# A change to a kernel

A Trainium2 kernel in raw Bass. Each change is traced through the code before it is run; then its result is given, and at the end why.

## The inputs

From the reference program:

~~~python
kernel_name = 'mk_audio_tower_d1_tok_audfeat512_r4_32d3b5'
~~~

The reference program's inputs, by name, type and shape:

~~~text
x: float32 [128, 256, 128]
L0_tok_W: float32 [1, 128]
L0_tok_b: float32 [1]
L0_attn_W_Q: float32 [128, 128]
L0_attn_W_K: float32 [128, 128]
L0_attn_W_V: float32 [128, 128]
L0_attn_W_G: float32 [128, 128]
L0_attn_W_O: float32 [128, 128]
L0_attn_gn_weight: float32 [128]
L0_attn_gn_bias: float32 [128]
L0_ffn_Wg: float32 [128, 8]
L0_ffn_W1: float32 [8, 128, 512]
L0_ffn_b1: float32 [8, 512]
L0_ffn_W2: float32 [8, 512, 128]
L0_ffn_b2: float32 [8, 128]
L0_ffn_ln_g: float32 [128]
L0_ffn_ln_b: float32 [128]
L0_ffn_out_g: float32 [128]
L0_ffn_out_b: float32 [128]
~~~

## The kernel

This version passes the check below. Parts that the changes do not touch are left out, as marked.

~~~python
from contextlib import ExitStack
import numpy as np
import concourse.bass as bass
from concourse import mybir
ALU = mybir.AluOpType
ACT = mybir.ActivationFunctionType
# ... lines 7 to 12 stand in the diff
BLOCK, TOPK = 128, 16
ROWS = B * S // BLOCK
HALVES = ROWS // P
T = S // BLOCK * TOPK
TILES = B * T // P
GT = 4
GN = GT * P
G = TILES // GT
HEADS, DH = 8, 16
# ... lines 22 to 27 stand in the diff
RING = 5
C_MASK, C_ID = 0, HEADS * P
C_PAR = C_ID + P
C_ROW8 = C_PAR + 2
# ... lines 32 to 39 stand in the diff
    s, t = p[:, None], p[None, :]
    seen = (s // T == t // T) & (t >= s)
    for h in range(HEADS):
        gamma = 1.0 - 2.0 ** (-5.0 - h)
        c[:, C_MASK + h * P:C_MASK + (h + 1) * P] = np.where(seen, gamma ** np.maximum(t - s, 0), 0.0)
    c[:, C_ID:C_ID + P] = np.eye(P)
    c[:, C_PAR] = DH ** -0.5 * (p // DH % 2 == 0)
    c[:, C_PAR + 1] = DH ** -0.5 * (p // DH % 2 == 1)
    c[:, C_ROW8:C_ROW8 + 8] = p[:, None] % 8 == np.arange(8)
# ... lines 49 to 63 stand in the diff
        def ps(name, shape):
            return ctx.enter_context(nc.psum_tensor(name, shape, F32))
        def sem(name):
            return ctx.enter_context(nc.semaphore(name))
        cst = sb("cst", [P, C_ALL])
        decay = cst[:, C_MASK:C_MASK + HEADS * P].rearrange("p (j n) -> p j n", j=4)
        ident = cst[:, C_ID:C_ID + P]
        tokw = sb("tokw", [P, D])
        tokb = sb("tokb", [P, 1])
        wq_s, wk_s, wo_s = sb("wq_s", [P, D]), sb("wk_s", [P, D]), sb("wo_s", [P, D])
        wvg = sb("wvg", [P, 2, D])
        vmean = sb("vmean", [P, HEADS])
        gnw, gnb = sb("gnw", [P, D]), sb("gnb", [P, D])
# ... lines 77 to 85 stand in the diff
        score2 = sb("score2", [P, BLOCK])
        best = sb("best", [P, TOPK])
        besti = sb("besti", [P, TOPK], U32)
# ... lines 89 to 91 left out
        hsel = sb("hsel", [P, TILES, D])
        stats = sb("stats", [P, 2, GT, 6])
        meanvar = sb("meanvar", [P, GT, 2])
        meanvar2 = sb("meanvar2", [P, GT, 2])
# ... lines 96 to 98 left out
        ln = sb("ln", [P, GT, D])
# ... lines 100 to 103 left out
        gts = sb("gts", [P, GT, D])
        retT = sb("retT", [P, GT, P])
        prob = sb("prob", [P, GT, HEADS, P])
# ... lines 107 to 111 left out
        gate = sb("gate", [P, GT, D])
        normed = sb("normed", [P, GT, D])
        normw = sb("normw", [P, GT, D])
        pre = sb("pre", [P, GT, D])
        th = sb("th", [P, GT, D])
        act_s = sb("act_s", [P, GT, D])
# ... lines 118 to 146 stand in the diff
        ps_ret, ps_a, ps_b, ps_c = bank
        s_cst, s_x0, s_w = sem("s_cst"), sem("s_tokw"), sem("s_weights")
        s_x = [sem(f"s_xchunk{i}") for i in range(RING)]
        s_score = sem("s_score")
        s_top = sem("s_top")
# ... lines 152 to 155 left out
        s_prep = sem("s_prep")
        s_b1t, s_b1 = sem("s_b1t"), sem("s_b1")
# ... lines 158 to 160 left out
        s_qc, s_kc, s_vc, s_gc = (sem(n) for n in ("s_qc", "s_kc", "s_vc", "s_gc"))
        s_sc, s_prob, s_ret, s_retc, s_tret = (sem(n) for n in ("s_sc", "s_prob", "s_ret", "s_retc", "s_tret"))
        s_sq, s_gvar, s_grs = sem("s_sq"), sem("s_gvar"), sem("s_grs")
        s_gate, s_norm, s_normw, s_pre = sem("s_gate"), sem("s_norm"), sem("s_normw"), sem("s_pre")
        s_th, s_act, s_tz, s_zT, s_wo = (sem(n) for n in ("s_th", "s_act", "s_tz", "s_zT", "s_wo"))
        s_stat2, s_rs2, s_nm2, s_xhat, s_hn2 = (sem(n) for n in ("s_stat2", "s_rs2", "s_nm2", "s_xhat", "s_hn2"))
# ... lines 167 to 176 stand in the diff
        down = [pscore[:, i].rearrange("p a b -> p (a b)") for i in range(2)]
        block = ctx.enter_context(nc.Block())
        def chunks_of(half, owner):
            return [half * NCH + k for k in range(NCH) if (k % 3 == 2 or k == 0) == bool(owner)]
        def here(p):
            return not isinstance(p, int) or 0 <= p < G
        def mix_schedule(eng, step):
            for i in range(-2, 3):
                step(i)
            with eng.Fori(3, G - 2) as i:
# ... lines 187 to 192 stand in the diff
                if c in mine:
                    eng.wait_ge(s_used, mine.index(c) + 1)
        def scored(eng, half):
            for owner, s_used in enumerate((s_score, s_scoreA)):
                eng.wait_ge(s_used, sum(len(chunks_of(h, owner)) for h in range(half + 1)))
        @block.sync
        def _(sp):
            sp.dma_start(tokw[:, :], tok_w[0].partition_broadcast(P)).then_inc(s_x0, 16)
            sp.dma_start(tokb[:, :], tok_b.partition_broadcast(P)).then_inc(s_x0, 16)
            for c in range(HALVES * NCH):
                half, k = c // NCH, c % NCH
                if c >= RING:
                    used_up(sp, c - RING)
                sp.dma_start(xring[:, c % RING, :], x_chunks[half * P:(half + 1) * P, k, :]).then_inc(s_x[c % RING], 16)
                if c == 3:
                    sp.dma_start(cst[:, :], consts).then_inc(s_cst, 16)
            sp.wait_ge(s_w0, 6)
# ... lines 210 to 224 stand in the diff
            nc.gpsimd.memset(halves[:, :], -0.5).then_inc(s_half, 1)
            pool.wait_ge(s_half, 1)
            def power(dst, base):
                return nc.gpsimd.tensor_tensor(dst, base, halves[:, 0:base.shape[1]], ALU.pow)
            def products(half):
                for c in chunks_of(half, 1):
                    pool.wait_ge(s_x[c % RING], 16 * (c // RING + 1))
                    rows = xring[:, c % RING, :].rearrange("p (t d) -> p t d", d=D)
                    nc.gpsimd.tensor_tensor(rows, rows, tokw[:, :].unsqueeze(1).to_broadcast([P, CH, D]),
                                            ALU.mult).then_inc(s_prod, 1)
            def gather(g):
                for t in range(g * GT, (g + 1) * GT):
# ... lines 237 to 242 stand in the diff
                        pool.wait_ge(s_pre, i - 1)
                    pool.wait_ge(s_gc, i)
                    nc.gpsimd.tensor_tensor(gate[:, :, :], gts[:, :, :],
                                            gnb[:, :].unsqueeze(1).to_broadcast([P, GT, D]), ALU.add).then_inc(s_gate, 1)
                if isinstance(i, int) and i == 2:
                    pool.wait_ge(s_index, 2)
                    for g in range(G // 2, G):
                        gather(g)
                if here(i - 2):
                    pool.wait_ge(s_stat2, (i - 2) * 2 + 2)
                    power(rstd2[:, :], var2[:, :]).then_inc(s_rs2, 1)
                    power(rstd3[:, :], var3[:, :]).then_inc(s_rs2, 1)
                if here(i - 1):
                    pool.wait_ge(s_gvar, i)
                    power(grstd[:, :], gvar2[:, :]).then_inc(s_grs, 1)
                    pool.wait_ge(s_norm, i)
                    nc.gpsimd.tensor_tensor(normw[:, :, :], normed[:, :, :],
# ... lines 260 to 269 stand in the diff
            for g in range(G // 2):
# ... lines 271 to 279 stand in the diff
                     (gnw[:, :], gn_w.partition_broadcast(P)), (gnb[:, :], gn_b.partition_broadcast(P)),
                     (outg[:, :], out_g.partition_broadcast(P)), (outb[:, :], out_b.partition_broadcast(P)),
                     (lng[:, :], ln_g.unsqueeze(1)), (lnb[:, :], ln_b.unsqueeze(1)),
                     (b1_rows[:, :], b1.rearrange("e (c p) -> (e c) p", p=P)), (b2_s[:, :, :], b2.unsqueeze(0))]
# ... lines 284 to 288 left out
            def sums(half):
                for c in chunks_of(half, 1):
                    act.wait_ge(s_prod, [n for h in range(HALVES) for n in chunks_of(h, 1)].index(c) + 1)
                    for t in range(CH):
                        row = xring[:, c % RING, t * D:(t + 1) * D]
# ... lines 294 to 296 left out
            def step(i):
# ... lines 298 to 320 left out
                if here(i + 1):
                    act.wait_ge(s_t1, i + 2)
                    nc.scalar.activation(lnT[:, :], ps_b[:, :], ACT.Copy).then_inc(s_lnT, 1)
                if here(i - 2):
# ... lines 325 to 330 stand in the diff
                    last.then_inc(s_xhat, 1)
                    for j in range(GT):
# ... lines 333 to 340 stand in the diff
                    nc.scalar.activation(kT[:, :], ps_b[:, :], ACT.Copy).then_inc(s_kc, 1)
                    act.wait_ge(s_q, i + 2)
                    for odd in range(2):
                        nc.scalar.activation(qeo[:, :, odd, :], ps_c[:, :].rearrange("p (t n) -> p t n", t=GT), ACT.Copy,
                                             scale=cst[:, C_PAR + odd:C_PAR + odd + 1]).then_inc(s_qc, 1)
# ... lines 346 to 348 left out
                if here(i + 2):
# ... lines 350 to 352 left out
                    for j in range(GT):
                        last = nc.scalar.activation(ln[:, j, :], hsel_g(i + 2, j), ACT.Identity,
                                                    scale=rstd1[:, j:j + 1], bias=nm1[:, j:j + 1])
# ... lines 356 to 359 left out
            sums(1)
# ... lines 361 to 376 stand in the diff
            wv_heads = wvg[:, 0, :].rearrange("p (h d) -> p h d", h=HEADS)
            nc.vector.tensor_reduce(vmean[:, :], wv_heads, AX_X, ALU.add).then_inc(s_w0, 1)
            dve.wait_ge(s_w0, 1)
            nc.vector.scalar_tensor_tensor(out=wv_heads, in0=vmean[:, :].unsqueeze(2).to_broadcast([P, HEADS, DH]),
# ... lines 381 to 388 left out
            nc.vector.tensor_tensor(b2rest2[:, :, :], b2rest[:, :, :], b2mid[:, :, :], ALU.subtract).then_inc(s_w0, 1)
            dve.wait_ge(s_w0, 5)
# ... lines 391 to 399 stand in the diff
                steps += 1
                instruction.then_inc(s_top, 1)
                dve.wait_ge(s_top, steps)
            def scores(chunks):
                for c in chunks:
                    half = c // NCH
                    dve.wait_ge(s_x[c % RING], 16 * (c // RING + 1))
                    for t in range(CH):
                        n = c % NCH * CH + t
                        row = xring[:, c % RING, t * D:(t + 1) * D]
                        last = nc.vector.tensor_tensor_reduce(
                            out=row, in0=row, in1=tokw[:, :],
                            scale=1.0, scalar=0.0, op0=ALU.mult, op1=ALU.add, accum_out=score[:, half, n:n + 1])
# ... lines 413 to 429 left out
            def statistics(stats_, meanvar_, rows):
                for j in range(GT):
                    nc.vector.bn_stats(stats_[:, j, :], rows[j])
                dve.drain()
                for j in range(GT):
                    nc.vector.bn_aggr(meanvar_[:, j, :], stats_[:, j, :])
                dve.drain()
            def hsel_g(g, j):
                return hsel[:, ds(g * GT + j, 1), :].rearrange("p a d -> p (a d)")
            def minus_mean(dst, meanvar_, rstd):
                return nc.vector.scalar_tensor_tensor(out=dst, in0=meanvar_[:, :, 0], scalar=-1.0, in1=rstd,
                                                      op0=ALU.mult, op1=ALU.mult)
# ... lines 442 to 446 left out
            def step(i):
                if here(i):
                    probs(i, 0)
                if here(i - 3):
                    dve.wait_ge(s_r, i - 2)
                    nc.vector.tensor_copy(logit[:, :, :], ps_a[:, 0:GT * E].rearrange("p (t e) -> p t e", e=E)).then_inc(s_logit, 1)
                    dve.drain()
                    for j in range(GT):
                        nc.vector.max(topg[:, j, :], logit[:, j, :])
# ... lines 456 to 464 stand in the diff
                    if i == 1:
                        select(1)
                if here(i - 2):
                    dve.wait_ge(s_wo, i - 1)
                    tiles = hsel[:, ds((i - 2) * GT, GT), :]
# ... lines 470 to 504 left out
                if here(i - 1):
                    dve.wait_ge(s_th, i)
                    nc.vector.scalar_tensor_tensor(out=act_s[:, :, :], in0=th[:, :, :], scalar=1.0, in1=pre[:, :, :],
                                                   op0=ALU.add, op1=ALU.mult).then_inc(s_act, 1)
# ... lines 509 to 514 stand in the diff
            nc.vector.tensor_scalar(esum[:, :], e2[:, :], 1.0, None, ALU.add).then_inc(s_rt, 1)
            dve.wait_ge(s_rt, 2)
# ... lines 517 to 566 stand in the diff
            pe.wait_ge(s_cst, 16)
            pe.transpose(ps_a[:, 0:E * HC], b1_rows[:, :], ident[0:E * HC, 0:E * HC]).then_inc(s_b1t, 1)
# ... lines 569 to 572 left out
            def turn(dst, src, done):
                for j in range(GT):
                    last = pe.transpose(dst[:, j * P:(j + 1) * P], src[:, j, :], ident)
# ... lines 576 to 592 left out
            def step(i):
# ... lines 594 to 604 left out
                if here(i):
# ... lines 606 to 609 left out
                    for j in range(GT):
                        last = pe.matmul(ps_a[:, j * D:(j + 1) * D], lnT[:, j * P:(j + 1) * P], wvg[:, 0, :], start=True, stop=True)
                    last.then_inc(s_v, 1)
                    if here(i - 2):
                        pe.wait_ge(s_zT, i - 1)
# ... lines 615 to 622 stand in the diff
                if here(i - 1):
# ... lines 624 to 655 left out
                if here(i - 2):
# ... lines 657 to 659 left out
                    for j in range(GT):
                        last = pe.matmul(ps_a[:, j * E:(j + 1) * E], xnTg[:, j * P:(j + 1) * P], wgate[:, :], start=True, stop=True)
# ... lines 662 to 696 stand in the diff
def kernel(**inputs):
# ... lines 698 to 700 left out
    arrays = {name: np.ascontiguousarray(inputs[name]) for name in _INS}
    arrays["consts"] = constants()
# ... lines 703 to 707 stand in the diff
~~~

## The check

Each version is built for the chip and then run in the instruction-level simulator with its race detector on. The run must end, and the outputs must be finite and agree with the reference within bounds. A version can fail by a data race, a semaphore race, a deadlock, NaN or inf, wrong values, a read of memory that it has not written, or a refusal by the build. The simulator fills memory that was never written with NaN and refuses most reads of bytes that still belong to an earlier tile.

## Change 1, to the kernel above

~~~diff
--- before.py
+++ after.py
@@ -7,6 +7,7 @@
 F32 = mybir.dt.float32
 BF16 = mybir.dt.bfloat16
 U32 = mybir.dt.uint32
+I32 = mybir.dt.int32
 AX_X = mybir.AxisListType.X
 P = 128
 B, S, D = 128, 256, 128
@@ -22,6 +23,10 @@
 E, HID = 8, 512
 HC = HID // P
 EPS = 1e-5
+REGION = TILES * P + P
+PAIRS = 2 * TILES * P
+SLOTS = 2 * TILES + E - 1
+XW = D + 2
 LOWEST = -3.4028234663852886e38
 CH = 16
 NCH = BLOCK // CH
@@ -32,8 +37,14 @@
 C_ROW16 = C_ROW8 + 8
 C_BASE = C_ROW16 + 16
 C_IOTA = C_BASE + 1
-C_HALF = C_IOTA + E
-C_ALL = C_HALF + 4
+C_REGION = C_IOTA + E
+C_PAD = C_REGION + E
+C_TOKEN = C_PAD + E
+C_TRI8 = C_TOKEN + GT
+C_TILE = C_TRI8 + E * E
+C_SLOT = C_TILE + TILES
+C_EARLIER = C_SLOT + 1
+C_ALL = C_EARLIER + P
 def constants():
     c = np.zeros((P, C_ALL), np.float32)
     p = np.arange(P)
@@ -49,15 +60,22 @@
     c[:, C_ROW16:C_ROW16 + 16] = p[:, None] // 8 == np.arange(16)
     c[:, C_BASE] = BLOCK * p
     c[:, C_IOTA:C_IOTA + E] = np.arange(E)
-    c[:, C_HALF:C_HALF + 4] = -0.5
+    c[:, C_REGION:C_REGION + E] = REGION * np.arange(E)
+    c[:, C_PAD:C_PAD + E] = REGION * np.arange(E) + s
+    c[:, C_TOKEN:C_TOKEN + GT] = 2 * (P * np.arange(GT) + s)
+    c[:, C_TRI8:C_TRI8 + E * E] = (np.arange(E)[None, :] <= np.arange(E)[:, None]).reshape(-1)
+    c[:, C_TILE:C_TILE + TILES] = P * np.arange(TILES)
+    c[:, C_SLOT] = p
+    c[:, C_EARLIER:C_EARLIER + P] = s < t
     return c
 ds = bass.ds
 SMALL = 14
 def program(nc, x, tok_w, tok_b, wq, wk, wv, wg, wo, gn_w, gn_b, ffn_wg, w1, b1, w2, b2,
-            ln_g, ln_b, out_g, out_b, consts, out):
+            ln_g, ln_b, out_g, out_b, consts, out, routed, pairs):
     x_chunks = x.rearrange("b (k c t) d -> (b k) c (t d)", c=NCH, t=CH)
     x_tokens = x.rearrange("b s d -> (b s) d")
     out_groups = out.rearrange("b t d -> (b t) d").rearrange("(g j p) d -> g p j d", j=GT, p=P)
+    pair_groups = pairs.rearrange("(g j p k) d -> g p j k d", j=GT, p=P, k=2)
     with ExitStack() as ctx:
         def sb(name, shape, dt=F32):
             return ctx.enter_context(nc.sbuf_tensor(name, shape, dt))
@@ -77,9 +95,8 @@
         outg, outb = sb("outg", [P, D]), sb("outb", [P, D])
         lng, lnb = sb("lng", [P, 1]), sb("lnb", [P, 1])
         wgate = sb("wgate", [P, E])
-        w1_s = sb("w1_s", [P, E, HID])
+        w1_s = sb("w1_s", [P, E, HID + HC])
         w2_s = sb("w2_s", [P, E, HC, D])
-        b1_s = sb("b1_s", [P, E * HC])
         b1_rows = sb("b1_rows", [E * HC, P])
         xring = sb("xring", [P, RING, CH * D])
         score = sb("score", [P, HALVES, BLOCK])
@@ -118,29 +135,54 @@
         actT = sb("actT", [P, GN])
         var2, rstd2 = sb("var2", [P, GT]), sb("rstd2", [P, GT])
         var3, rstd3 = sb("var3", [P, GT]), sb("rstd3", [P, GT])
-        var4, rstd4 = sb("var4", [P, GT]), sb("rstd4", [P, GT])
+        var4, rstd4 = sb("var4", [P, 2, GT]), sb("rstd4", [P, 2, GT])
         xnTg = sb("xnTg", [P, GN])
         topg, topig = sb("topg", [P, GT, 8]), sb("topig", [P, GT, 8], U32)
         hn2 = sb("hn2", [P, TILES, D])
         xhat = sb("xhat", [P, GT, D])
-        xnT = sb("xnT", [P, G, GN])
         logit = sb("logit", [P, GT, E])
         top12 = sb("top12", [P, TILES, 2])
-        topif = sb("topif", [P, TILES, 2])
         gap = sb("gap", [P, TILES])
         e2 = sb("e2", [P, TILES])
         esum = sb("esum", [P, TILES])
         conf12 = sb("conf12", [P, TILES, 2])
-        pick1, pick2 = sb("pick1", [P, TILES, E]), sb("pick2", [P, TILES, E])
-        conf = sb("conf", [P, TILES, E])
-        hid = xring[:, :, :].rearrange("p a b -> p (a b)")[:, 0:2 * HC * GN].rearrange("p (a c n) -> p a c n", a=2, c=HC)
+        topf = sb("topf", [P, 2, GT])
+        pick = sb("pick", [P, 2, GT, E])
+        chosen = sb("chosen", [P, GT, E], BF16)
+        chosen_sum = sb("chosen_sum", [P, E])
+        before = sb("before", [P, E], BF16)
+        earlier, ones = sb("earlier", [P, P], BF16), sb("ones", [P, P], BF16)
+        rank = sb("rank", [P, GT, E])
+        rank_pick = sb("rank_pick", [P, 2, GT, E])
+        posf = sb("posf", [P, 2, GT])
+        pos = sb("pos", [P, 2 * GT], U32)
+        xrow = sb("xrow", [P, 2, GT, XW])
+        zrow = sb("zrow", [P, XW])
+        count = sb("count", [P, E])
+        padpos = sb("padpos", [P, E], U32)
+        reached, ntiles = sb("reached", [P, E, TILES]), sb("ntiles", [P, E])
+        tri, ends = sb("tri", [P, E, E]), sb("ends", [P, E])
+        passed, jump, jumps = sb("passed", [P, E]), sb("jump", [P, E]), sb("jumps", [P, E])
+        slot_row, slot_e, slot_in = sb("slot_row", [P, 1]), sb("slot_e", [P, 1]), sb("slot_in", [P, 1])
+        slot_cols = sb("slot_cols", [P, 2])
+        table = sb("table", [1, 2 * P], I32)
+        xin = sb("xin", [P, 4, XW])
+        ids, dest = sb("ids", [P, 4, 2], U32), sb("dest", [P, 4], U32)
+        xT = sb("xT", [P, 2, P])
+        w1_now = sb("w1_now", [P, 2, HID + HC])
+        hid = sb("hid", [P, 2, HC, P])
+        yslot = sb("yslot", [P, 4, D])
+        ypair = xring[:, :, :].rearrange("p a b -> p (a b)")[:, 0:G * GT * 2 * D].rearrange(
+            "p (g t k d) -> p g t k d", g=G, t=GT, k=2)
         b2hi, b2mid, b2lo = sb("b2hi", [1, E, D], BF16), sb("b2mid", [1, E, D], BF16), sb("b2lo", [1, E, D], BF16)
         b2rest, b2rest2, b2_s = (hn2[0:1, n * E:(n + 1) * E, :] for n in range(3))
         b2_parts = sb("b2_parts", [3, E, D], BF16)
         ones3 = sb("ones3", [3, P], BF16)
-        acc, y, yw = ln, act_s, xhat
-        yo = sb("yo", [P, 2, GT, D])
-        meanvar3 = sb("meanvar3", [P, GT, 2])
+        acc1 = [th, gts]
+        acc, y, yw = [ln, normed], [act_s, pre], [normw, gate]
+        nm4 = sb("nm4", [P, 2, GT])
+        yo = prob[:, 0].rearrange("p (a t) d -> p a t d", a=2)
+        meanvar3 = [meanvar, meanvar2]
         stats3 = sb("stats3", [P, GT, 6])
         bank = [ps(f"bank{i}", [P, 512]) for i in range(4)]
         pscore = ps("pscore", [P, 4, 2, 2 * P])
@@ -167,10 +209,17 @@
         s_t3, s_xnT, s_r, s_logit, s_tc = (sem(n) for n in ("s_t3", "s_xnT", "s_r", "s_logit", "s_tc"))
         s_rt = sem("s_router")
         s_e2 = sem("s_e2")
-        s_conft, s_confT = sem("s_conft"), sem("s_confT")
-        s_up, s_hid, s_down, s_acc = sem("s_up"), sem("s_hid"), sem("s_down"), sem("s_acc")
-        s_b2 = sem("s_b2")
-        s_y, s_stat3, s_rs3, s_fin = sem("s_y"), sem("s_stat3"), sem("s_rs3"), sem("s_fin")
+        s_pick, s_rank, s_rankc, s_pos, s_row = (sem(n) for n in ("s_pick", "s_rank", "s_rankc", "s_pos", "s_row"))
+        s_scat, s_zrow, s_pad, s_ztile = sem("s_scattered"), sem("s_zero_rows"), sem("s_padded"), sem("s_zero_tile")
+        s_cnt, s_slot, s_tab, s_tabT = sem("s_counts"), sem("s_slot"), sem("s_table"), sem("s_tableT")
+        s_xin = [sem(f"s_xin{u}") for u in range(4)]
+        s_pairs = [sem(f"s_pairs{u}") for u in range(4)]
+        s_ids, s_dest = sem("s_ids"), sem("s_dest")
+        s_xt, s_xTc, s_w1, s_up, s_hid, s_down, s_y = (sem(n) for n in ("s_xt", "s_xTc", "s_w1", "s_up", "s_hid", "s_down", "s_y"))
+        s_load = [sem("s_load0"), sem("s_load1")]
+        s_acc1, s_acc, s_stat3, s_rs4, s_nm4, s_norm4, s_mul4, s_fin = (sem(n) for n in (
+            "s_acc1", "s_acc", "s_stat3", "s_rs4", "s_nm4", "s_norm4", "s_mul4", "s_fin"))
+        s_hb = sem("s_hb")
         s_out = [sem("s_out0"), sem("s_out1")]
         s_half, s_w0, s_parts = sem("s_half"), sem("s_w0"), sem("s_parts")
         s_wbig = sem("s_wbig")
@@ -187,6 +236,20 @@
                 step(i)
             for i in range(G - 2, G + 3):
                 step(i)
+        def repeat(eng, step, count, unroll):
+            last = (count - 1) // unroll
+            for u in range(unroll):
+                step(0, u)
+            with eng.Fori(1, last) as i:
+                for u in range(unroll):
+                    step(i, u)
+            for u in range(count - last * unroll):
+                step(last, u)
+        def exists(n, count):
+            return not isinstance(n, int) or 0 <= n < count
+        def ahead(i, u, by, unroll):
+            i, u = i + (u + by) // unroll, (u + by) % unroll
+            return i * unroll + u, i, u
         def used_up(eng, c):
             for owner, s_used in enumerate((s_score, s_scoreA)):
                 mine = [n for h in range(HALVES) for n in chunks_of(h, owner)]
@@ -210,15 +273,35 @@
             for n, part in enumerate((b2hi, b2mid, b2lo)):
                 sp.dma_start(b2_parts[n:n + 1, :, :], part[:, :, :]).then_inc(s_parts, 16)
             for e in range(E):
-                sp.dma_start(w1_s[:, e, :], w1[e]).then_inc(s_wbig, 16)
+                sp.dma_start(w1_s[:, e, 0:HID], w1[e]).then_inc(s_wbig, 16)
                 sp.dma_start(w2_s[:, e, :, :], w2[e].rearrange("(c p) d -> p c d", p=P)).then_inc(s_wbig, 16)
-            with sp.Fori(0, G // 2) as i:
-                for odd in range(2):
-                    g = i * 2 + odd
-                    sp.wait_ge(s_fin, (g + 1) * (GT + 3))
-                    sp.dma_start(out_groups[g], yo[:, odd, :, :]).then_inc(s_out[odd], 16)
+            sp.wait_ge(s_zrow, 2)
+            sp.dma_start(routed[E * REGION:E * REGION + P, :], zrow[:, :]).then_inc(s_ztile, 16)
+            sp.wait_ge(s_tabT, 1)
+            sp.wait_ge(s_scat, 16 * 2 * TILES)
+            sp.wait_ge(s_pad, 16 * E)
+            sp.wait_ge(s_ztile, 16)
+            def load_slot(i, u):
+                s = i * 4 + u
+                row = sp.value_load(table[0:1, ds(s, 1)], min_val=0, max_val=E * REGION)
+                if exists(s - 4, SLOTS):
+                    sp.wait_ge(s_xt, s - 3)
+                    sp.wait_ge(s_ids, s - 3)
+                sp.dma_start(xin[:, u, :], routed[ds(row, P), :]).then_inc(s_xin[u], 16)
+            repeat(sp, load_slot, SLOTS, 4)
+            for u in range(4):
+                sp.wait_ge(s_pairs[u], 16 * len(range(u, SLOTS, 4)))
+            for g in range(G):
+                if g >= 2:
+                    sp.wait_ge(s_load[g % 2], 16 * (g // 2))
+                sp.dma_start(ypair[:, g, :, :, :], pair_groups[g]).then_inc(s_load[g % 2], 16)
+            def store(i, odd):
+                g = i * 2 + odd
+                sp.wait_ge(s_fin, g + 1)
+                sp.dma_start(out_groups[g], yo[:, odd, :, :]).then_inc(s_out[odd], 16)
+            repeat(sp, store, G, 2)
             for odd in range(2):
-                sp.wait_ge(s_out[odd], 16 * (G // 2) + 1)
+                sp.wait_ge(s_out[odd], 16 * (G // 2))
         @block.gpsimd
         def _(pool):
             nc.gpsimd.memset(vpad[:, :, :, :], 0.0).then_inc(s_zero, 1)
@@ -237,6 +320,12 @@
                     nc.gpsimd.indirect_dma_start(
                         out=hsel[:, t, :], out_offset=None, in_=x_tokens,
                         in_offset=bass.IndirectOffsetOnAxis(ap=index[:, t:t + 1], axis=0)).then_inc(s_gather[g], 16)
+            def scatter(choice):
+                for t in range(GT):
+                    n = choice * GT + t
+                    nc.gpsimd.indirect_dma_start(
+                        out=routed, out_offset=bass.IndirectOffsetOnAxis(ap=pos[:, n:n + 1], axis=0),
+                        in_=xrow[:, choice, t, :], in_offset=None).then_inc(s_scat, 16)
             def step(i):
                 if here(i - 1):
                     if here(i - 2):
@@ -260,10 +349,17 @@
                                             gnw[:, :].unsqueeze(1).to_broadcast([P, GT, D]), ALU.mult).then_inc(s_normw, 1)
                     pool.wait_ge(s_normw, i)
                     pool.wait_ge(s_gate, i)
+                    if here(i - 3):
+                        pool.wait_ge(s_pos, i - 2)
                     nc.gpsimd.tensor_tensor(pre[:, :, :], normw[:, :, :], gate[:, :, :], ALU.add).then_inc(s_pre, 1)
                 if here(i + 2):
                     pool.wait_ge(s_stat1, i + 3)
                     power(rstd1[:, :], var1[:, :]).then_inc(s_rs1, 1)
+                if here(i - 3):
+                    if not here(i - 1):
+                        pool.wait_ge(s_pos, i - 2)
+                    scatter(0)
+                    scatter(1)
             pool.wait_ge(s_x0, 32)
             products(0)
             pool.wait_ge(s_index, 1)
@@ -271,9 +367,33 @@
                 gather(g)
             products(1)
             mix_schedule(pool, step)
-            with pool.Fori(0, G) as g:
+            pool.wait_ge(s_zrow, 2)
+            pool.wait_ge(s_cnt, 2)
+            for e in range(E):
+                nc.gpsimd.indirect_dma_start(
+                    out=routed, out_offset=bass.IndirectOffsetOnAxis(ap=padpos[:, e:e + 1], axis=0),
+                    in_=zrow[:, :], in_offset=None).then_inc(s_pad, 16)
+            def scatter_slot(i, u):
+                s = i * 4 + u
+                pool.wait_ge(s_ids, s + 1)
+                pool.wait_ge(s_y, s + 1)
+                nc.gpsimd.tensor_tensor(dest[:, u:u + 1], ids[:, u, 0:1], ids[:, u, 1:2], ALU.add).then_inc(s_dest, 1)
+                pool.drain()
+                nc.gpsimd.indirect_dma_start(
+                    out=pairs, out_offset=bass.IndirectOffsetOnAxis(ap=dest[:, u:u + 1], axis=0),
+                    in_=yslot[:, u, :], in_offset=None,
+                    bounds_check=PAIRS - 1, oob_is_err=False).then_inc(s_pairs[u], 16)
+            repeat(pool, scatter_slot, SLOTS, 4)
+            def finish(i, odd):
+                g = i * 2 + odd
                 pool.wait_ge(s_stat3, g + 1)
-                power(rstd4[:, :], var4[:, :]).then_inc(s_rs3, 1)
+                power(rstd4[:, odd, :], var4[:, odd, :]).then_inc(s_rs4, 1)
+                pool.wait_ge(s_norm4, g + 1)
+                if exists(g - 2, G):
+                    pool.wait_ge(s_fin, g - 1)
+                nc.gpsimd.tensor_tensor(yw[odd][:, :, :], y[odd][:, :, :], outg[:, :].unsqueeze(1).to_broadcast([P, GT, D]),
+                                        ALU.mult).then_inc(s_mul4, 1)
+            repeat(pool, finish, G, 2)
         @block.scalar
         def _(act):
             small = [(wq_s[:, :], wq), (wk_s[:, :], wk), (wo_s[:, :], wo), (wvg[:, 0, :], wv), (wvg[:, 1, :], wg), (wgate[:, :], ffn_wg),
@@ -325,6 +445,7 @@
                     act.wait_ge(s_nm2, (i - 2) * 2 + 2)
                     if here(i - 3):
                         act.wait_ge(s_t3, i - 2)
+                        act.wait_ge(s_row, i - 2)
                     for j in range(GT):
                         last = nc.scalar.activation(xhat[:, j, :], hsel_g(i - 2, j), ACT.Identity,
                                                     scale=rstd3[:, j:j + 1], bias=nm3[:, j:j + 1])
@@ -333,8 +454,7 @@
                         nc.scalar.activation(hn2[:, ds((i - 2) * GT + j, 1), :].rearrange("p a d -> p (a d)"), hsel_g(i - 2, j),
                                              ACT.Identity, scale=rstd2[:, j:j + 1], bias=nm2[:, j:j + 1]).then_inc(s_hn2, 1)
                     act.wait_ge(s_t3, i - 1)
-                    nc.scalar.activation(xnTg[:, :], ps_c[:, :], ACT.Identity, scale=lng[:, 0:1], bias=lnb[:, 0:1])
-                    nc.scalar.activation(xnT[:, ds(i - 2, 1), :].rearrange("p a n -> p (a n)"), ps_c[:, :], ACT.Identity,
+                    nc.scalar.activation(xnTg[:, :], ps_c[:, :], ACT.Identity,
                                          scale=lng[:, 0:1], bias=lnb[:, 0:1]).then_inc(s_xnT, 1)
                 if here(i + 1):
                     act.wait_ge(s_k, i + 2)
@@ -361,16 +481,40 @@
             mix_schedule(act, step)
             act.wait_ge(s_rt, 1)
             nc.scalar.activation(e2[:, :], gap[:, :], ACT.Exp).then_inc(s_e2, 1)
-            act.wait_ge(s_b1, 1)
-            with act.Fori(0, G) as g:
-                for e in range(E):
-                    for c in range(HC):
-                        n = e * HC + c
-                        act.wait_ge(s_up, g * (E * HC) + n + 1)
-                        if n >= 2 * HC and c == 0:
-                            act.wait_ge(s_down, g * E + e - 1)
-                        nc.scalar.activation(hid[:, e % 2, c, :], bank[n % 4][:, :], ACT.Gelu_apprx_tanh,
-                                             bias=b1_s[:, n:n + 1]).then_inc(s_hid, 1)
+            def xT_out(n, u):
+                act.wait_ge(s_xt, n + 1)
+                if exists(n - 2, SLOTS):
+                    act.wait_ge(s_up, n - 1)
+                nc.scalar.activation(xT[:, u % 2, :], bank[u % 2][:, 0:P], ACT.Identity,
+                                     scale=lng[:, 0:1], bias=lnb[:, 0:1]).then_inc(s_xTc, 1)
+            def hidden(n, u):
+                act.wait_ge(s_up, n + 1)
+                if exists(n - 2, SLOTS):
+                    act.wait_ge(s_down, n - 1)
+                for c in range(HC):
+                    nc.scalar.activation(hid[:, u % 2, c, :], bank[2 + u % 2][:, c * P:(c + 1) * P], ACT.Gelu_apprx_tanh,
+                                         bias=w1_now[:, u % 2, HID + c:HID + c + 1]).then_inc(s_hid, 1)
+            def slot(i, u):
+                n, _, v = ahead(i, u, 2, 4)
+                if exists(n, SLOTS):
+                    xT_out(n, v)
+                n, _, v = ahead(i, u, 1, 4)
+                if exists(n, SLOTS):
+                    hidden(n, v)
+            xT_out(0, 0)
+            xT_out(1, 1)
+            hidden(0, 0)
+            repeat(act, slot, SLOTS, 4)
+            def finish(i, odd):
+                g = i * 2 + odd
+                act.wait_ge(s_nm4, g + 1)
+                if exists(g - 2, G):
+                    act.wait_ge(s_mul4, g - 1)
+                for j in range(GT):
+                    last = nc.scalar.activation(y[odd][:, j, :], acc[odd][:, j, :], ACT.Identity,
+                                                scale=rstd4[:, odd, j:j + 1], bias=nm4[:, odd, j:j + 1])
+                last.then_inc(s_norm4, 1)
+            repeat(act, finish, G, 2)
         @block.vector
         def _(dve):
             dve.wait_ge(s_w, 16 * SMALL)
@@ -391,9 +535,18 @@
             nc.vector.tensor_copy(b2lo[:, :, :], b2rest2[:, :, :]).then_inc(s_w0, 1)
             nc.vector.memset(ones3[:, :], 1.0).then_inc(s_prep, 1)
             dve.wait_ge(s_b1t, 1)
-            nc.vector.tensor_copy(b1_s[:, :], ps_a[:, 0:E * HC]).then_inc(s_b1, 1)
+            nc.vector.tensor_copy(w1_s[:, :, HID:HID + HC], ps_a[:, 0:E * HC].rearrange("p (e c) -> p e c", c=HC)).then_inc(s_b1, 1)
+            nc.vector.memset(ones[:, :], 1.0)
+            nc.vector.memset(before[:, :], 0.0)
+            nc.vector.memset(zrow[:, 0:D], 0.0).then_inc(s_zrow, 1)
+            nc.vector.memset(zrow[:, D:XW], float(PAIRS)).then_inc(s_zrow, 1)
+            for choice in range(2):
+                nc.vector.memset(xrow[:, choice, :, D + 1], float(choice))
             dve.wait_ge(s_x0, 32)
             dve.wait_ge(s_cst, 16)
+            nc.vector.tensor_copy(earlier[:, :], cst[:, C_EARLIER:C_EARLIER + P]).then_inc(s_prep, 1)
+            nc.vector.tensor_scalar(xrow[:, :, :, D], cst[:, C_TOKEN:C_TOKEN + GT].unsqueeze(1).to_broadcast([P, 2, GT]),
+                                    -2.0 * GN, None, ALU.add)
             steps = 0
             def chain(instruction):
                 nonlocal steps
@@ -456,9 +609,34 @@
                     dve.drain()
                     for j in range(GT):
                         nc.vector.max_index(topig[:, j, :], topg[:, j, :], logit[:, j, :])
-                    nc.vector.tensor_copy(top12[:, ds((i - 3) * GT, GT), :], topg[:, :, 0:2])
-                    dve.drain()
-                    nc.vector.tensor_copy(topif[:, ds((i - 3) * GT, GT), :], topig[:, :, 0:2]).then_inc(s_tc, 1)
+                    nc.vector.tensor_copy(top12[:, ds((i - 3) * GT, GT), :], topg[:, :, 0:2]).then_inc(s_tc, 1)
+                    dve.drain()
+                    nc.vector.tensor_copy(topf[:, :, :], topig[:, :, 0:2].rearrange("p t k -> p k t"))
+                    dve.drain()
+                    nc.vector.tensor_tensor(pick[:, :, :, :].rearrange("p k t e -> p (k t) e"),
+                                            cst[:, C_IOTA:C_IOTA + E].unsqueeze(1).to_broadcast([P, 2 * GT, E]),
+                                            topf[:, :, :].rearrange("p k t -> p (k t)").unsqueeze(2).to_broadcast([P, 2 * GT, E]),
+                                            ALU.is_equal)
+                    dve.drain()
+                    nc.vector.tensor_tensor(chosen[:, :, :], pick[:, 0], pick[:, 1], ALU.add).then_inc(s_pick, 1)
+                    if here(i - 4):
+                        dve.wait_ge(s_scat, (i - 3) * 2 * GT * 16)
+                    nc.vector.tensor_copy(xrow[:, :, :, 0:D], xhat[:, :, :].unsqueeze(1).to_broadcast([P, 2, GT, D])).then_inc(s_row, 1)
+                    nc.vector.tensor_scalar(xrow[:, :, :, D], xrow[:, :, :, D], 2.0 * GN, None, ALU.add)
+                    dve.drain()
+                    nc.vector.tensor_reduce(chosen_sum[:, :], chosen[:, :, :].rearrange("p t e -> p e t"), AX_X, ALU.add)
+                    dve.wait_ge(s_rank, i - 2)
+                    nc.vector.tensor_tensor(rank[:, :, :], ps_c[:, 0:GT * E].rearrange("p (t e) -> p t e", e=E),
+                                            cst[:, C_REGION:C_REGION + E].unsqueeze(1).to_broadcast([P, GT, E]),
+                                            ALU.add).then_inc(s_rankc, 1)
+                    dve.drain()
+                    nc.vector.tensor_tensor(before[:, :], before[:, :], chosen_sum[:, :], ALU.add).then_inc(s_rankc, 1)
+                    nc.vector.tensor_tensor(rank_pick[:, :, :, :], pick[:, :, :, :],
+                                            rank[:, :, :].unsqueeze(1).to_broadcast([P, 2, GT, E]), ALU.mult)
+                    dve.drain()
+                    nc.vector.tensor_reduce(posf[:, :, :], rank_pick[:, :, :, :], AX_X, ALU.add)
+                    dve.drain()
+                    nc.vector.tensor_copy(pos[:, :], posf[:, :, :].rearrange("p k t -> p (k t)")).then_inc(s_pos, 1)
                 if isinstance(i, int) and i in (0, 1):
                     mine = chunks_of(1, 0)
                     scores(mine[:3] if i == 0 else mine[3:])
@@ -509,6 +687,34 @@
             scores(chunks_of(0, 0))
             select(0)
             mix_schedule(dve, step)
+            done = 0
+            def seq(instruction):
+                nonlocal done
+                done += 1
+                instruction.then_inc(s_slot, 1)
+                dve.wait_ge(s_slot, done)
+            dve.wait_ge(s_cnt, 1)
+            seq(nc.vector.tensor_copy(count[:, :], ps_b[:, 0:E]))
+            nc.vector.tensor_tensor(padpos[:, :], count[:, :], cst[:, C_PAD:C_PAD + E], ALU.add).then_inc(s_cnt, 1)
+            seq(nc.vector.tensor_tensor(reached[:, :, :], count[:, :].unsqueeze(2).to_broadcast([P, E, TILES]),
+                                        cst[:, C_TILE:C_TILE + TILES].unsqueeze(1).to_broadcast([P, E, TILES]), ALU.is_gt))
+            seq(nc.vector.tensor_reduce(ntiles[:, :], reached[:, :, :], AX_X, ALU.add))
+            seq(nc.vector.tensor_tensor(tri[:, :, :], ntiles[:, :].unsqueeze(1).to_broadcast([P, E, E]),
+                                        cst[:, C_TRI8:C_TRI8 + E * E].rearrange("p (a b) -> p a b", b=E), ALU.mult))
+            seq(nc.vector.tensor_reduce(ends[:, :], tri[:, :, :], AX_X, ALU.add))
+            seq(nc.vector.tensor_scalar(passed[:, :], ends[:, :], cst[:, C_SLOT:C_SLOT + 1], None, ALU.is_le))
+            seq(nc.vector.tensor_scalar(jump[:, :], ntiles[:, :], -float(P), float(REGION), ALU.mult, ALU.add))
+            seq(nc.vector.tensor_tensor(jumps[:, :], jump[:, :], passed[:, :], ALU.mult))
+            seq(nc.vector.tensor_reduce(slot_row[:, :], jumps[:, 0:E - 1], AX_X, ALU.add))
+            seq(nc.vector.tensor_reduce(slot_e[:, :], passed[:, 0:E - 1], AX_X, ALU.add))
+            seq(nc.vector.tensor_scalar(slot_row[:, :], slot_row[:, :], cst[:, C_BASE:C_BASE + 1], -float(E * REGION),
+                                        ALU.add, ALU.add))
+            seq(nc.vector.tensor_scalar(slot_in[:, :], passed[:, E - 1:E], -1.0, 1.0, ALU.mult, ALU.add))
+            seq(nc.vector.tensor_tensor(slot_row[:, :], slot_row[:, :], slot_in[:, :], ALU.mult))
+            nc.vector.tensor_scalar(slot_cols[:, 0:1], slot_row[:, :], float(E * REGION), None, ALU.add).then_inc(s_tab, 1)
+            nc.vector.tensor_copy(slot_cols[:, 1:2], slot_e[:, :]).then_inc(s_tab, 1)
+            dve.wait_ge(s_tab, 3)
+            nc.vector.tensor_copy(table[:, :], ps_c[0:1, 0:2 * P]).then_inc(s_tabT, 1)
             dve.wait_ge(s_tc, G)
             nc.vector.tensor_tensor(gap[:, :], top12[:, :, 1], top12[:, :, 0], ALU.subtract).then_inc(s_rt, 1)
             dve.wait_ge(s_e2, 1)
@@ -517,50 +723,68 @@
             nc.vector.reciprocal(conf12[:, :, 0], esum[:, :]).then_inc(s_rt, 1)
             dve.wait_ge(s_rt, 3)
             nc.vector.tensor_tensor(conf12[:, :, 1], conf12[:, :, 0], e2[:, :], ALU.mult).then_inc(s_rt, 1)
-            iota = cst[:, C_IOTA:C_IOTA + E].unsqueeze(1).to_broadcast([P, TILES, E])
-            for k, pick in enumerate((pick1, pick2)):
-                nc.vector.tensor_tensor(pick[:, :, :], iota, topif[:, :, k:k + 1].to_broadcast([P, TILES, E]),
-                                        ALU.is_equal).then_inc(s_rt, 1)
-            dve.wait_ge(s_rt, 6)
-            for k, pick in enumerate((pick1, pick2)):
-                nc.vector.tensor_tensor(pick[:, :, :], pick[:, :, :], conf12[:, :, k:k + 1].to_broadcast([P, TILES, E]),
-                                        ALU.mult).then_inc(s_rt, 1)
-            dve.wait_ge(s_rt, 8)
-            nc.vector.tensor_tensor(conf[:, :, :], pick1[:, :, :], pick2[:, :, :], ALU.add).then_inc(s_acc, 1)
-            dve.wait_ge(s_acc, 1)
+            dve.wait_ge(s_rt, 4)
             dve.wait_ge(s_hn2, TILES)
-            for odd in range(2):
-                dve.sem_inc(s_out[odd], 1)
-            with dve.Fori(0, G // 2) as i:
-                for odd in range(2):
-                    g = i * 2 + odd
-                    for e in range(E):
-                        dve.wait_ge(s_down, g * E + e + 1)
-                        for j in range(GT):
-                            scale = conf[:, ds(g * GT + j, 1), e:e + 1].rearrange("p a b -> p (a b)")
-                            before = hn2[:, ds(g * GT + j, 1), :].rearrange("p a d -> p (a d)") if e == 0 else acc[:, j, :]
-                            if e:
-                                dve.wait_ge(s_acc, g * (E * GT) + (e - 1) * GT + j + 2)
-                            nc.vector.scalar_tensor_tensor(out=acc[:, j, :], in0=down[e % 2][:, j * D:(j + 1) * D],
-                                                           scalar=scale, in1=before,
-                                                           op0=ALU.mult, op1=ALU.add).then_inc(s_acc, 1)
-                    dve.wait_ge(s_acc, (g + 1) * (E * GT) + 1)
-                    statistics(stats3, meanvar3, [acc[:, j, :] for j in range(GT)])
-                    nc.vector.tensor_scalar(var4[:, :], meanvar3[:, :, 1], EPS, None, ALU.add).then_inc(s_stat3, 1)
-                    dve.wait_ge(s_rs3, g + 1)
+            for g in range(G):
+                tiles = hsel[:, g * GT:(g + 1) * GT, :]
+                nc.vector.tensor_tensor(tiles, tiles, outb[:, :].unsqueeze(1).to_broadcast([P, GT, D]),
+                                        ALU.add).then_inc(s_hb, 1)
+            dve.wait_ge(s_hb, G)
+            def first_weights(n, u):
+                e = dve.value_load(table[0:1, ds(n + P, 1)], min_val=0, max_val=E - 1)
+                nc.vector.tensor_copy(w1_now[:, u % 2, :], w1_s[:, ds(e, 1), :].rearrange("p a b -> p (a b)")).then_inc(s_w1, 1)
+            def slot(i, u):
+                s = i * 4 + u
+                if exists(s - 4, SLOTS):
+                    dve.wait_ge(s_dest, s - 3)
+                n, _, v = ahead(i, u, 2, 4)
+                if exists(n, SLOTS):
+                    dve.wait_ge(s_hid, (s + 1) * HC)
+                dve.wait_ge(s_xin[u], (i + 1) * 16)
+                nc.vector.tensor_copy(ids[:, u, :], xin[:, u, D:XW]).then_inc(s_ids, 1)
+                if exists(n, SLOTS):
+                    first_weights(n, v)
+                dve.wait_ge(s_down, s + 1)
+                if exists(s - 4, SLOTS):
+                    dve.wait_ge(s_pairs[u], i * 16)
+                nc.vector.tensor_copy(yslot[:, u, :], down[u % 2][:, 0:D]).then_inc(s_y, 1)
+            dve.wait_ge(s_wbig, 16 * 2 * E)
+            first_weights(0, 0)
+            first_weights(1, 1)
+            repeat(dve, slot, SLOTS, 4)
+            def sum_up(n, i, odd):
+                dve.wait_ge(s_load[odd], (i + 1) * 16)
+                if exists(n - 2, G):
+                    dve.wait_ge(s_norm4, n - 1)
+                for k, (src, dst) in enumerate(((None, acc1[odd]), (acc1[odd], acc[odd]))):
                     for j in range(GT):
-                        nc.vector.tensor_scalar(y[:, j, :], acc[:, j, :], meanvar3[:, j, 0:1], rstd4[:, j:j + 1],
-                                                ALU.subtract, ALU.mult).then_inc(s_fin, 1)
-                    dve.wait_ge(s_fin, g * (GT + 3) + GT)
-                    nc.vector.tensor_tensor(yw[:, :, :], y[:, :, :], outg[:, :].unsqueeze(1).to_broadcast([P, GT, D]),
-                                            ALU.mult).then_inc(s_fin, 1)
-                    dve.wait_ge(s_fin, g * (GT + 3) + GT + 1)
-                    nc.vector.tensor_tensor(y[:, :, :], yw[:, :, :], outb[:, :].unsqueeze(1).to_broadcast([P, GT, D]),
-                                            ALU.add).then_inc(s_fin, 1)
-                    dve.wait_ge(s_fin, g * (GT + 3) + GT + 2)
-                    dve.wait_ge(s_out[odd], i * 16 + 1)
-                    nc.vector.tensor_tensor(yo[:, odd, :, :], y[:, :, :], hsel[:, ds(g * GT, GT), :],
-                                            ALU.add).then_inc(s_fin, 1)
+                        tile = n * GT + j
+                        before_ = src[:, j, :] if k else hn2[:, ds(tile, 1), :].rearrange("p a d -> p (a d)")
+                        nc.vector.scalar_tensor_tensor(
+                            out=dst[:, j, :], in0=ypair[:, ds(n, 1), j, k, :].rearrange("p a d -> p (a d)"),
+                            scalar=conf12[:, ds(tile, 1), k:k + 1].rearrange("p a b -> p (a b)"), in1=before_,
+                            op0=ALU.mult, op1=ALU.add)
+                    dve.drain()
+            def spread_of(n, odd):
+                statistics(stats3, meanvar3[odd], [acc[odd][:, j, :] for j in range(GT)])
+                nc.vector.tensor_scalar(var4[:, odd, :], meanvar3[odd][:, :, 1], EPS, None, ALU.add).then_inc(s_stat3, 1)
+            def finish(i, odd):
+                g = i * 2 + odd
+                n, ni, v = ahead(i, odd, 1, 2)
+                if exists(n, G):
+                    sum_up(n, ni, v)
+                dve.wait_ge(s_rs4, g + 1)
+                minus_mean(nm4[:, odd, :], meanvar3[odd], rstd4[:, odd, :]).then_inc(s_nm4, 1)
+                if exists(n, G):
+                    spread_of(n, v)
+                dve.wait_ge(s_mul4, g + 1)
+                if exists(g - 2, G):
+                    dve.wait_ge(s_out[odd], i * 16)
+                nc.vector.tensor_tensor(yo[:, odd, :, :], yw[odd][:, :, :], hsel[:, ds(g * GT, GT), :],
+                                        ALU.add).then_inc(s_fin, 1)
+            sum_up(0, 0, 0)
+            spread_of(0, 0)
+            repeat(dve, finish, G, 2)
         @block.tensor
         def _(pe):
             pe.wait_ge(s_w, 16 * SMALL)
@@ -615,8 +839,23 @@
                     for j in range(GT):
                         last = pe.matmul(ps_b[:, j * D:(j + 1) * D], lnT[:, j * P:(j + 1) * P], wvg[:, 1, :], start=True, stop=True)
                     last.then_inc(s_g, 1)
+                if here(i - 3):
+                    pe.wait_ge(s_pick, i - 2)
+                    if here(i + 0):
+                        pe.wait_ge(s_qc, i * 2 + 2)
+                    if here(i - 4):
+                        pe.wait_ge(s_rankc, (i - 3) * 2)
+                    seen = ps_c[:, 0:GT * E].rearrange("p (t e) -> p t e", e=E)
+                    pe.matmul(seen, earlier[:, :], chosen[:, :, :], start=True, stop=False)
+                    for t in range(GT - 1):
+                        pe.matmul(seen[:, t + 1:GT, :], ones[:, :], chosen[:, t:t + 1, :].to_broadcast([P, GT - 1 - t, E]),
+                                  start=False, stop=False)
+                    pe.matmul(seen, ones[:, :], before[:, :].unsqueeze(1).to_broadcast([P, GT, E]),
+                              start=False, stop=True).then_inc(s_rank, 1)
                 if here(i - 2):
                     pe.wait_ge(s_zT, i - 1)
+                    if here(i - 3):
+                        pe.wait_ge(s_rankc, (i - 2) * 2)
                     for j in range(GT):
                         last = pe.matmul(ps_c[:, j * D:(j + 1) * D], actT[:, j * P:(j + 1) * P], wo_s[:, :], start=True, stop=True)
                     last.then_inc(s_wo, 1)
@@ -662,35 +901,55 @@
                     last.then_inc(s_r, 1)
             index_turn(0)
             pe.wait_ge(s_b1, 1)
-            pe.wait_ge(s_prep, 3)
+            pe.wait_ge(s_prep, 4)
             pe.wait_ge(s_index, 1)
             mix_schedule(pe, step)
-            pe.wait_ge(s_logit, G)
+            pe.wait_ge(s_rankc, 2 * G)
+            pe.matmul(ps_b[:, 0:E], ones[:, :], before[:, :], start=True, stop=True).then_inc(s_cnt, 1)
+            pe.wait_ge(s_tab, 2)
+            for k in range(2):
+                last = pe.matmul(ps_c[0:1, k * P:(k + 1) * P], slot_cols[:, k:k + 1], ident, start=True, stop=True)
+            last.then_inc(s_tab, 1)
             pe.wait_ge(s_wbig, 16 * 2 * E)
             pe.wait_ge(s_parts, 48)
-            with pe.Fori(0, G) as g:
-                def up(e):
-                    for c in range(HC):
-                        n = e * HC + c
-                        if n >= 4:
-                            pe.wait_ge(s_hid, g * (E * HC) + n - 3)
-                        pe.matmul(bank[n % 4][:, :], w1_s[:, e, c * P:(c + 1) * P],
-                                  xnT[:, ds(g, 1), :].rearrange("p a n -> p (a n)"), start=True, stop=True).then_inc(s_up, 1)
-                def lower(e):
-                    pe.wait_ge(s_hid, g * (E * HC) + (e + 1) * HC)
-                    pe.wait_ge(s_acc, g * (E * GT) + max(e - 1, 0) * GT + 1)
-                    for j in range(GT):
-                        dst = down[e % 2][:, j * D:(j + 1) * D]
-                        pe.matmul(dst, ones3[:, :], b2_parts[:, e, :], start=True, stop=False)
-                        for c in range(HC):
-                            last = pe.matmul(dst, hid[:, e % 2, c, j * P:(j + 1) * P], w2_s[:, e, c, :],
-                                             start=False, stop=(c == HC - 1))
-                    last.then_inc(s_down, 1)
-                up(0)
-                for e in range(E):
-                    if e + 1 < E:
-                        up(e + 1)
-                    lower(e)
+            pe.wait_ge(s_tabT, 1)
+            def turn_slot(n, i, u):
+                pe.wait_ge(s_xin[u], (i + 1) * 16)
+                if exists(n - 2, SLOTS):
+                    pe.wait_ge(s_xTc, n - 1)
+                pe.transpose(bank[u % 2][:, 0:P], xin[:, u, 0:D], ident).then_inc(s_xt, 1)
+            def up(n, u):
+                pe.wait_ge(s_xTc, n + 1)
+                pe.wait_ge(s_w1, n + 1)
+                if exists(n - 2, SLOTS):
+                    pe.wait_ge(s_hid, (n - 1) * HC)
+                for c in range(HC):
+                    last = pe.matmul(bank[2 + u % 2][:, c * P:(c + 1) * P], w1_now[:, u % 2, c * P:(c + 1) * P], xT[:, u % 2, :],
+                                     start=True, stop=True)
+                last.then_inc(s_up, 1)
+            def lower(n, u):
+                e = pe.value_load(table[0:1, ds(n + P, 1)], min_val=0, max_val=E - 1)
+                pe.wait_ge(s_hid, (n + 1) * HC)
+                if exists(n - 2, SLOTS):
+                    pe.wait_ge(s_y, n - 1)
+                dst = down[u % 2][:, 0:D]
+                pe.matmul(dst, ones3[:, :], b2_parts[:, ds(e, 1), :].rearrange("p a d -> p (a d)"), start=True, stop=False)
+                for c in range(HC):
+                    last = pe.matmul(dst, hid[:, u % 2, c, :], w2_s[:, ds(e, 1), c, :].rearrange("p a d -> p (a d)"),
+                                     start=False, stop=(c == HC - 1))
+                last.then_inc(s_down, 1)
+            def slot(i, u):
+                n, ni, v = ahead(i, u, 2, 4)
+                if exists(n, SLOTS):
+                    turn_slot(n, ni, v)
+                n, ni, v = ahead(i, u, 1, 4)
+                if exists(n, SLOTS):
+                    up(n, v)
+                lower(i * 4 + u, u)
+            turn_slot(0, 0, 0)
+            turn_slot(1, 0, 1)
+            up(0, 0)
+            repeat(pe, slot, SLOTS, 4)
 _INS = ["x", "L0_tok_W", "L0_tok_b", "L0_attn_W_Q", "L0_attn_W_K", "L0_attn_W_V", "L0_attn_W_G", "L0_attn_W_O",
         "L0_attn_gn_weight", "L0_attn_gn_bias", "L0_ffn_Wg", "L0_ffn_W1", "L0_ffn_b1", "L0_ffn_W2", "L0_ffn_b2",
         "L0_ffn_ln_g", "L0_ffn_ln_b", "L0_ffn_out_g", "L0_ffn_out_b"]
@@ -703,5 +962,7 @@
     args = [nc.dram_tensor(name, a.shape, mybir.dt.from_np(a.dtype), kind="ExternalInput").ap()
             for name, a in arrays.items()]
     out = nc.dram_tensor("out", (B, T, D), F32, kind="ExternalOutput").ap()
-    program(nc, *args, out)
+    routed = nc.dram_tensor("routed", (E * REGION + P, XW), F32, kind="Internal").ap()
+    pairs = nc.dram_tensor("pairs", (PAIRS, D), F32, kind="Internal").ap()
+    program(nc, *args, out, routed, pairs)
     return run_bass_kernel_spmd(nc, [arrays], core_ids=[0]).results[0]["out"]
~~~

### Trace

1. Hunks in order.
- Constants: REGION, PAIRS, SLOTS, XW and new columns of `cst`; C_HALF goes.
- DRAM `routed`, `pairs` and the view `pair_groups`.
- Buffers: `w1_s` widened, `b1_s`, `xnT`, `topif`, `conf`, `pick1/2` gone. New `pick`, `chosen`, `before`, `xrow`, `pos`, `table`, `xin`, `w1_now`, `hid`, `yslot`. Aliases `ypair` on xring, `yo` on prob, `acc`, `y`, `yw`, `acc1` on mix buffers.
- Semaphores for ranks, scatters, slots and the finish; helpers `repeat`, `exists`, `ahead`.
- SP: zero tile, slot loads, pair loads, stores.
- Pool: scatters in the mix, pads, `scatter_slot`, `finish`.
- ACT: s_row wait, one xnTg copy, slots, finish.
- DVE: presets, ranks in step, table, slots, sums.
- PE: rank matmuls in ps_c, counts, table, slots.
- Host: two internal DRAM tensors.

2. Numbers: TILES=32, G=8, REGION=4224, PAIRS=8192, SLOTS=71, XW=130. Sum of ceil(c/128) over 8 experts with 8192 pairs is at most 64+7=71, so the slots suffice.

3. SBUF. Added: cst 241*4=964, xrow 4160, zrow 520, reached 1024, table 1024, xin 2080, xT 1024, w1_now 4128, hid 4096, yslot 2048, the small ones about 1970; about 23040. Removed: xnT 16384, yo 4096, picks and conf 3072, topif 256, meanvar3 32; 23840. The widened w1_s costs 128 and b1_s returns 128. The total does not grow. `ypair` takes 8192 of xring's 10240 elements; PSUM is unchanged.

4. Routing arithmetic. `seen` starts with strictly-lower `earlier` (s<t) over all 32 columns, adds tile t to tiles t+1.., then `before`. That gives the count of earlier tokens for each expert. `before` is bf16 but at most 32 per partition, hence exact; `chosen` is 0 or 1; the reduction goes to fp32. Position is region plus rank, at most 33791, exact in fp32.

5. Do the rank matmuls overwrite ps_c early? At step i, ps_c last held q of group i; `pe.wait_ge(s_qc, i * 2 + 2)` covers both copies. At i=8, with no q, it last held the t3 transposes of group 5, read by the xnTg copy; the PE router matmul that reads xnTg precedes in queue order, though its wait is in left-out lines. The next writer, wo, waits `s_rankc (i-2)*2`, which is group i-3's evacuation. For i=3: s_rankc>=2, two increments per group. Closed.

6. `chosen` and `before` against PE reads: DVE waits `s_rank, i - 2` before updating `before`, and the next `chosen` follows that wait. PE for group i-3 waits `s_rankc (i-3)*2`, so it sees the previous `before`. Drains sit between each dependent pair (topf, pick, chosen, chosen_sum, rank, posf).

7. `xrow` and `pos` against scatters: DVE waits `s_scat, (i-3)*128`; at i=4, 128 = 8 scatters*16. Group i-3 cannot scatter until its s_pos, so no later DMA can fill that count. Column D starts at token-1024 and gains 1024 per group: 2*(512g+128t+p). Column D+1 is the choice. This matches `(g j p k)`. `pos` column choice*4+t matches `(k t)`.

8. Could the mix deadlock? DVE at step i needs PE's rank, which needs s_pick from the same DVE block, sent earlier. ACT waits s_row i-2, sent before DVE waits s_rank. Pool's s_pos wait before `pre` needs no later pool work: s_scat concerns step i-1's scatters. The PE parts before rank in printed lines need s_zT i-1, for group i-2, whose act_s came at DVE step i-1. No cycle shows.

9. `xhat`: DVE reads group i-3 after s_r, ACT overwrites after `s_row, i - 2`. Closed.

10. Is every `routed` row that is read written? Expert e fills count rows, and pads write count..count+127, within 4224 even at 4096. Tiles reach less than count+128. Empty slots read row 33792, written by the s_ztile DMA. SP waits s_scat 16*64=1024, s_pad 128, s_ztile 16. Pad ids are 8192+8192=16384, above the bounds check 8191, so they are dropped. All 8192 pair rows are written.

11. Table. Slot row is 128s + passed*(4224-128*ntiles), clamped to 33792 by slot_in; slot_e stops at 7. s_tab goes 1, 2 by DVE, 3 by PE. `table` is written under s_tabT; SP and PE wait for it. DVE's own `value_load` has no s_tabT wait: could it read before the copy lands? The Trainium skill's VectorE page says a drain gap alone does not make a read safe, but a semaphore or an intervening op does. Between lie the s_rt 4 and s_hb G waits on later DVE instructions, which end after the table copy. Closed.

12. Slots: `repeat` with 71 and 4 runs i=0, Fori 1..16, then 3 steps at 17: slots 0..70. In the Fori the largest ahead index is 16*4+5=69; at i=17, u=0 it is 70, u=1 gives 71 and is skipped.
- xin[u]: SP waits s_xt and s_ids at s-3. At s=4 both need 1, slot 0 consumed.
- bank 0/1: PE waits s_xTc n-1; xT: ACT waits s_up n-1; bank 2/3: s_hid (n-1)*4; hid: s_down n-1; down: s_y n-1.
- w1_now[s%2]: DVE waits s_hid (s+1)*4 before weights s+2, covering matmul and bias reads.
- yslot: s_pairs[u] i*16; ids: s_dest s-3; dest: protected because s_y s+1 follows that s_pairs wait.
- The offset `dest` is written by Pool and read by Pool's DMA; `pool.drain()` stands between. The Trainium skill names a drain as waiting for the engine to go idle, so this closes.

13. Slot deadlock: DVE slot s waits hid(s), needing up(s) and weights(s), which DVE gave in slot s-2. PE's lower(s) is preceded by turn(s+2), needing xin(s+2), which needs ids(s-2), done. up(s+1) needs weights(s+1) from DVE slot s-1. It moves.

14. Entering the slot phase: the removed s_logit wait is covered by s_rankc 2G, since each logit copy precedes. ps_b counts are read before s_tab; ps_c table before s_tabT. pscore is older DVE work, ordered by the same wait.

15. w1_s bias columns 512..515 are written by DVE while SP writes 0..511: disjoint bytes. DVE waits s_wbig 256 before reading; `ones` and `before` precede the s_prep increment, and PE now waits 4.

16. Pair loads: SP waits 16*18,18,18,17. s_load alternates and waits before reuse. ypair overwrites xring long after scoring, ordered through s_tabT from DVE.

17. Finish: sum_up(n) waits s_norm4 n-1 (ACT read of acc n-2). At g=0, sum_up(1), s_rs4 1, nm4, spread_of(1), s_mul4 1. Pool for g=1 needs s_stat3 2, already sent. yw waits s_fin g-1, y waits s_mul4 g-1, yo waits s_out[odd] i*16. nm4[odd] is rewritten after s_mul4 of g-2. The final wait of 64 is four stores each. outb is folded into hsel after s_hn2 32, when ACT has read it. The value matches: hn2 + both weighted outputs, normalised, times outg, plus hsel and outb.

18. Names: in the DVE block the tensor `before` is no longer shadowed, since sum_up uses `before_`. `halves[:, 0:base.shape[1]]` with var4[:, odd, :] is 4 wide. Closed.

19. Weighing: no fault was found. The riskiest new access is the indirect scatter by `dest` into `pairs`, closed by `pool.drain()` and SP's s_pairs waits; next the DVE `value_load` of `table`, closed by the s_hb wait. Residual risk lies in left-out lines around ps_c and ps_b. The forecast is a pass.

Verdict before the run: it passes the check (chance of passing: 82 in 100).

### Result

The version passed the check.

## Why change 1 passed

A near version failed with a data race:

~~~text
RaceCondition: Single-core race (core 0)
READ(chosen_sum) without proper synchronization with prior op WRITE(chosen_sum) which is DVE instruction #457, but this READ is only synchronized with DVE instructions through #456.
Prior Instruction I-1944 : DVE TensorReduce out=[dt.float32@chosen_sum_set:[[8, 128], [1, 8]]] in=[dt.bfloat16@chosen_set:[[32, 128], [1, 8], [8, 4]]] op=AluOpType.add axis=AxisListType.X 
Current Instruction I-1947 : DVE TensorTensor out=[dt.bfloat16@before_set:[[8, 128], [1, 8]]] in=[dt.bfloat16@before_set:[[8, 128], [1, 8]], dt.float32@chosen_sum_set:[[8, 128], [1, 8]]] op=AluOpType.add  update:S[s_rankc]++1
~~~

From that version to this one:

~~~diff
--- before.py
+++ after.py
@@ -211,5 +211,5 @@
         s_e2 = sem("s_e2")
         s_pick, s_rank, s_rankc, s_pos, s_row = (sem(n) for n in ("s_pick", "s_rank", "s_rankc", "s_pos", "s_row"))
-        s_scat, s_zrow, s_pad = sem("s_scattered"), sem("s_zero_rows"), sem("s_padded")
+        s_scat, s_zrow, s_pad, s_ztile = sem("s_scattered"), sem("s_zero_rows"), sem("s_padded"), sem("s_zero_tile")
         s_cnt, s_slot, s_tab, s_tabT = sem("s_counts"), sem("s_slot"), sem("s_table"), sem("s_tableT")
         s_xin = [sem(f"s_xin{u}") for u in range(4)]
@@ -277,8 +277,9 @@
                 sp.dma_start(w2_s[:, e, :, :], w2[e].rearrange("(c p) d -> p c d", p=P)).then_inc(s_wbig, 16)
             sp.wait_ge(s_zrow, 2)
-            sp.dma_start(routed[E * REGION:E * REGION + P, :], zrow[:, :]).then_inc(s_pad, 16)
+            sp.dma_start(routed[E * REGION:E * REGION + P, :], zrow[:, :]).then_inc(s_ztile, 16)
             sp.wait_ge(s_tabT, 1)
             sp.wait_ge(s_scat, 16 * 2 * TILES)
-            sp.wait_ge(s_pad, 16 * (E + 1))
+            sp.wait_ge(s_pad, 16 * E)
+            sp.wait_ge(s_ztile, 16)
             def load_slot(i, u):
                 s = i * 4 + u
@@ -629,6 +630,6 @@
                                             cst[:, C_REGION:C_REGION + E].unsqueeze(1).to_broadcast([P, GT, E]),
                                             ALU.add).then_inc(s_rankc, 1)
+                    dve.drain()
                     nc.vector.tensor_tensor(before[:, :], before[:, :], chosen_sum[:, :], ALU.add).then_inc(s_rankc, 1)
-                    dve.drain()
                     nc.vector.tensor_tensor(rank_pick[:, :, :, :], pick[:, :, :, :],
                                             rank[:, :, :].unsqueeze(1).to_broadcast([P, 2, GT, E]), ALU.mult)
@@ -748,4 +749,5 @@
                     dve.wait_ge(s_pairs[u], i * 16)
                 nc.vector.tensor_copy(yslot[:, u, :], down[u % 2][:, 0:D]).then_inc(s_y, 1)
+            dve.wait_ge(s_wbig, 16 * 2 * E)
             first_weights(0, 0)
             first_weights(1, 1)
~~~

The weakest point is the `chosen_sum` chain in the new DVE rank block. `tensor_reduce(chosen_sum...)` writes it. Then come `dve.wait_ge(s_rank, i - 2)`, the `rank` add, and the `before` update that reads `chosen_sum`. The s_rank wait cannot cover the reduce: PE sends s_rank from matmuls that wait on s_pick, which DVE increments before the reduce. The line that orders the pair is the `dve.drain()` between the `rank` add and the `before` update.

In the near version that drain stood after the update. The message names the pair: I-1944, the reduce, is DVE #457, and the read in I-1947 is synchronized only through #456. Moving the drain up one instruction orders reduce before read, and it still separates the `rank` write from the `rank_pick` multiply. PE's read of `before` is ordered by s_rankc on the update itself.

The deciding rule comes from the message: a DVE read needs explicit ordering after an earlier DVE write. The Trainium skill's VectorE page says the automatic DRAIN does not make such a read safe, yet reports that one intervening DVE op removed the stale read. The `rank` add intervenes here, so the checker is stricter than that measurement. A chip run of the near version is not run.

The trace in hindsight. The forecast was right. Step 6 decided the tested pair: "Drains sit between each dependent pair" includes `chosen_sum`, and the printed drain before the `before` update bears it out. It did not single out that the drain's position matters, and step 19 ranked the `dest` scatter and the `table` load as riskier. Recounted: 241 net new `cst` columns (245 added, the 4 of C_HALF removed), 23840 bytes removed, 71 slots, top ahead index 69 in the loop, s_scat 1024, s_pad 128. Steps 5 and 8 leaned on left-out lines around ps_c and the mix; the pass settles those for the simulator. Step 11's argument for the DVE `value_load` of `table` was also accepted by the checker, which settles nothing about the chip.

To carry over. When a chain of small same-engine DVE ops is added, match each read with the latest drain or wait that covers its writer, including writers two ops back; a wait on another engine's semaphore helps only if that engine was signalled after the write.
